# A change to a kernel

A Trainium2 kernel in raw Bass. Each change is traced through the code before it is run; then its result is given, and at the end why.

## The inputs

The reference program's inputs, by name, type and shape:

~~~text
x: float32 [6250, 128]
src: int32 [106250]
dst: int32 [106250]
edge_attr_3: float32 [106250, 3]
edge_attr_64: float32 [106250, 64]
edge_weight: float32 [106250]
L0_gnn_virt_h: float32 [1, 128]
L0_gnn_virt_edge_index: int32 [2, 1]
L0_gnn_Wq: float32 [128, 128]
L0_gnn_bq: float32 [128]
L0_gnn_Wk: float32 [128, 128]
L0_gnn_bk: float32 [128]
L0_gnn_Wv: float32 [128, 128]
L0_gnn_bv: float32 [128]
L1_gnn_W1n: float32 [128, 128]
L1_gnn_b1n: float32 [128]
L1_gnn_W2n: float32 [128, 128]
L1_gnn_b2n: float32 [128]
L1_gnn_W1e: float32 [64, 128]
L1_gnn_b1e: float32 [128]
L1_gnn_W2e: float32 [128, 128]
L1_gnn_b2e: float32 [128]
L1_gnn_gin_eps: float32 []
L1_gnn_rms_w: float32 [128]
L2_gnn_W_up0: float32 [32, 32]
L2_gnn_W_up1: float32 [32, 32]
L2_gnn_mlp_w0: float32 [8, 64]
L2_gnn_mlp_b0: float32 [64]
L2_gnn_mlp_w1: float32 [64, 64]
L2_gnn_mlp_b1: float32 [64]
L2_gnn_mlp_w2: float32 [64, 128]
L2_gnn_mlp_b2: float32 [128]
L2_gnn_W_out0: float32 [64, 32]
L2_gnn_W_out1: float32 [64, 32]
L3_gnn_W_src: float32 [128, 128]
L3_gnn_b_src: float32 [128]
L3_gnn_W_dst: float32 [128, 128]
L3_gnn_b_dst: float32 [128]
L3_gnn_W_v: float32 [128, 128]
L3_gnn_b_v: float32 [128]
~~~

## The kernel

This version passes the check below. Parts that the changes do not touch are left out, as marked.

~~~python
from contextlib import ExitStack
import concourse.bass as bass
from concourse import mybir
P = 128
N_NODES = 6250
N_EDGES = 106250
D = 128
BLOCK = 4
STREAMS = 4
X_TILES = 12
N_TILES = -(-N_NODES // P)
N_CHUNKS = -(-N_EDGES // P)
GROUP = 4
ROUND = 10
SPAN = 5
N_GROUPS = -(-(N_CHUNKS + N_TILES - 1) // (GROUP * ROUND)) * ROUND
N_ITEMS = GROUP * N_GROUPS
ITEM_TILES = -(-N_ITEMS // P)
ITEMS_PAD = ITEM_TILES * P
N_BLOCKS = -(-N_TILES // BLOCK)
LONG_ROUND, MSG_ROUND = 20, 16
LEAD0, LEAD2 = 7, 6
CHUNK_GROUPS = -(-N_CHUNKS // GROUP)
BEHIND = (N_TILES - 1 + GROUP - 1) // GROUP
# ... lines 25 to 28 left out
MUL, NB, RH = 32, 8, 64
SQ3 = 3.0 ** 0.5
AVG = 16.0
FAR = 1 << 20
STEP = 2.0 ** 106
# ... lines 34 to 37 left out
I32 = mybir.dt.int32
BF16 = mybir.dt.bfloat16
ALU = mybir.AluOpType
ACT = mybir.ActivationFunctionType
AX = mybir.AxisListType
DVE_ENGINE = mybir.EngineType.DVE
PE_ENGINE = mybir.EngineType.PE
# ... lines 45 to 50 stand in the diff
W2 = 256
W3 = 256
SIDE = 256
ACC_W = 3 * D
class Counter:
    def __init__(self, sem, by=1, base=0):
        self.sem, self.by, self.base, self.at, self.per, self.round = sem, by, base, 0, 0, 0
    def did(self, instruction):
        instruction.then_inc(self.sem, self.by)
        self.at += self.by
        return self, self.at
def wait(engine, *marks):
    last = {}
    for counter, at in marks:
        last[counter] = max(at, last.get(counter, 0))
    for counter, at in last.items():
        engine.wait_ge(counter.sem, counter.round * counter.per + (counter.base + at))
class Phase(ExitStack):
# ... lines 69 to 71 left out
    def sb(self, name, shape, dt=F32):
        return self.enter_context(self.nc.sbuf_tensor(f"{self.tag}_{name}", shape, dt))
    def sem(self, name):
        self.sems.append(self.nc.alloc_semaphore(f"{self.tag}_{name}"))
        return self.sems[-1]
    def end(self):
        self.earlier.extend(self.sems)
# ... lines 79 to 108 left out
def build(nc, a):
    PE, V, A, G, SP = nc.tensor, nc.vector, nc.scalar, nc.gpsimd, nc.sync
    ENGINES = (PE, V, A, G, SP)
    earlier, cleared = [], Counter(nc.alloc_semaphore("cleared"))
# ... lines 113 to 115 left out
    item_rows = dram("item_rows", [3, ITEMS_PAD], I32)
# ... lines 117 to 121 left out
    kv_t = dram("kv_t", [N_TILES * P, 2 * D])
    x1_t = dram("x1_t", [N_TILES * P, D + 1])
    up_t = dram("up_t", [N_TILES * P, D])
    fsv_t = dram("fsv_t", [N_TILES * P, 2 * D])
    def by_tile(table):
        return table.rearrange("(t p) d -> p t d", p=P)
    def carry(engine, sem):
        engine.sem_inc(sem, 1)
    def sb(ctx, name, shape, dt=F32):
        return ctx.enter_context(nc.sbuf_tensor(name, shape, dt))
    x = sb(root, "x", [P, N_TILES, D])
    acc = sb(root, "acc", [P, N_TILES, ACC_W])
    local = sb(root, "local", [P, ITEMS_PAD])
    src = sb(root, "src", [P, ITEMS_PAD + SPAN * GROUP], I32)
    inv_root_deg = sb(root, "inv_root_deg", [P, N_TILES])
    w_sdv, b_sdv = (sb(root, n, [P, 3 * D]) for n in ("w_sdv", "b_sdv"))
    src_c = sb(root, "src_c", [P, ITEM_TILES * P], I32)
    of_nodes = sb(root, "of_nodes", [P, 7, D])
    w2e, w1n, w2n, w_up, b2e, b2n, rms_w = (of_nodes[:, n, :] for n in range(7))
    w_out = sb(root, "w_out", [P, 2, D])
    b1n, eps1 = sb(root, "b1n", [P, 1]), sb(root, "eps1", [P, 1])
    ident = sb(root, "ident", [P, P])
    node_iota = sb(root, "node_iota", [P, P])
    ones_col = sb(root, "ones_col", [P, 1])
    tile_of = sb(root, "tile_of", [1, ITEMS_PAD], I32)
    node_step = sb(root, "node_step", [P, 1])
    banks = root.enter_context(nc.psum_tensor("banks", [P, 8, 512], F32))
    bank = [banks[:, i, :] for i in range(8)]
    def side(tiles):
        return acc[:, tiles, SIDE:SIDE + D]
    def vec_row(v):
        return v.rearrange("(a n) -> a n", a=1).to_broadcast([P, v.shape[0]])
    def vec_col(v):
        return v.rearrange("(n a) -> n a", a=1)
    def counters(ctx):
        return lambda name, by=1: Counter(ctx.sem(name), by)
    def tables(ctx, closing, loaded_x, loaded_qkv, made_ident, cleared_x, first_weights):
        w_qkv, b_qkv = first_weights
        make = counters(ctx)
        pe, v, act, g = make("pe"), make("v"), make("act"), make("g")
        dma = lambda name: make(name, 16)
        d_head, d_out, d_rows, d_tile, d_ints, d_chunks = (
            dma(n) for n in ("d_head", "d_out", "d_rows", "d_tile", "d_ints", "d_chunks"))
        firsts = sb(ctx, "firsts", [P, ITEM_TILES, 2], I32)
        lasts = sb(ctx, "lasts", [P, ITEM_TILES, 1], I32)
        m = v.did(V.memset(firsts[:], 0))
        m = v.did(V.memset(lasts[:], 0))
        wait(SP, m)
        whole = N_CHUNKS // P
        rest = N_CHUNKS - whole * P
        with nc.allow_non_contiguous_dma(reason="a few destinations of each chunk"):
            for to, cols in ((firsts, slice(0, 2)), (lasts, slice(P, P + 1))):
                of = a["int_rows"][:, cols]
# ... lines 175 to 182 stand in the diff
        for n, name in enumerate(("k", "v", "q")):
            A.dma_start(w_qkv[:, n * D:(n + 1) * D], a[f"L0_gnn_W{name}"]).then_inc(loaded_qkv, 16)
            A.dma_start(b_qkv[:, n * D:(n + 1) * D], vec_row(a[f"L0_gnn_b{name}"])).then_inc(loaded_qkv, 16)
        iota_i = sb(ctx, "iota_i", [P, ITEMS_PAD], I32)
        item_i = sb(ctx, "item_i", [P, ITEM_TILES], I32)
        m1 = g.did(G.iota(iota_i[:], pattern=[[1, ITEMS_PAD]], base=0, channel_multiplier=0))
        m2 = g.did(G.iota(item_i[:], pattern=[[P, ITEM_TILES]], base=0, channel_multiplier=1))
        ones, above = sb(ctx, "ones", [P, P]), sb(ctx, "above", [P, P])
        g.did(G.memset(ident[:], 0.0))
        g.did(G.memset(ones_col[:], 1.0))
        m3 = g.did(G.memset(ones[:], 1.0))
# ... lines 194 to 199 stand in the diff
        iota = sb(ctx, "iota", [P, ITEMS_PAD])
        item_no = sb(ctx, "item_no", [P, ITEM_TILES])
        wait(V, m1, m2)
        m_iota = v.did(V.tensor_copy(iota[:], iota_i[:]))
        m = v.did(V.tensor_copy(item_no[:], item_i[:]))
        v.did(V.tensor_copy(node_iota[:], iota_i[:, 0:P]))
        wait(V, m)
        v.did(V.tensor_scalar(node_step[:], item_no[:, 0:1], STEP, None, ALU.mult))
        yield V, 1.5
        tiles_i = sb(ctx, "tiles_i", [P, 3, ITEM_TILES], I32)
# ... lines 210 to 218 left out
        m = v.did(V.tensor_scalar(upto[:], tiles[:, 2, :], float(N_TILES - 1), 1.0, ALU.min, ALU.add))
        ma = v.did(V.memset(found_by[:, :, 0:1], 1.0))
        mb = v.did(V.scalar_tensor_tensor(out=found_by[:, :, 1:2], in0=tiles[:, 1, :].unsqueeze(2), scalar=-1.0,
                                          in1=tiles[:, 0, :].unsqueeze(2), op0=ALU.add, op1=ALU.subtract))
        mc = v.did(V.tensor_scalar(padding[:], item_no[:], float(N_CHUNKS), float(FAR), ALU.is_ge, ALU.mult))
        wait(V, m)
        m = v.did(V.tensor_tensor(count[:], upto[:], tiles[:, 1, :], ALU.subtract))
# ... lines 226 to 230 left out
        m_upto = v.did(V.tensor_tensor(upto[:], upto[:], count[:], ALU.subtract))
# ... lines 232 to 235 left out
        before = sb(ctx, "before", [P, ITEM_TILES])
# ... lines 237 to 241 left out
        for k in range(ITEM_TILES):
            yield V, 0.6
            m = v.did(V.tensor_scalar(hit[:, k, :], iota[:], before[:, k:k + 1], None, ALU.is_ge))
        yield PE, 6.0
        wait(PE, m, ma, mb)
        for n in range(ITEM_TILES):
            for k in range(ITEM_TILES):
                m = PE.matmul(bank[7][:, 2 * n:2 * n + 2], hit[:, k, n * P:(n + 1) * P], found_by[:, k, :],
                              start=(k == 0), stop=(k == ITEM_TILES - 1))
# ... lines 251 to 259 stand in the diff
        wait(V, m)
# ... lines 261 to 327 stand in the diff
            yield A, 0.7
            wait(A, m)
            copied[n % 2] = act.did(A.activation((local, src)[k][:, lo * P:hi * P], to, ACT.Copy))
        yield A, 1.0
        wait(A, rows_in)
        m = act.did(A.activation(rows_f[:], rows_i[:], ACT.Copy))
        for n, lo in enumerate((0, 4)):
            hi = min(lo + 4, ITEM_TILES)
            to = bank[6 + n][:, 0:(hi - lo) * P]
            yield PE, 1.0
            wait(PE, m, copied[n])
            for q in range(lo, hi):
                mt = PE.transpose(to[:, (q - lo) * P:(q - lo + 1) * P], rows_f[:, q, :], ident[:])
# ... lines 341 to 343 left out
            copied[n] = act.did(A.activation(src_c[:, lo * P:hi * P], to, ACT.Copy))
        yield V, 1.2
        wait(V, m_near)
        m_reset = v.did(V.tensor_tensor(reset[:], near[:, :, 0:P], near[:, :, 1:], ALU.subtract))
        v.did(V.memset(src[:, ITEMS_PAD:], 0))
        yield SP, 0.9
# ... lines 350 to 355 stand in the diff
    class Stream:
        def __init__(self, ctx, number, n_streams):
            self.ctx, self.number = ctx, number
            self.pe, self.v, self.act, self.g = (Counter(ctx.sem(f"{n}{number}")) for n in ("pe", "v", "act", "g"))
            self.out = Counter(ctx.sem(f"out{number}"), 16)
            self.small = self.sb("small", [P, 5, BLOCK])
            self.stats = self.sb("stats", [P, BLOCK, 6])
            self.mean_var = self.sb("mean_var", [P, BLOCK, 2])
            self.n_banks = 2 if n_streams <= STREAMS else 1
            self.bank = [bank[self.n_banks * number + n % self.n_banks] for n in range(2)]
        def sb(self, name, shape, dt=F32):
            return self.ctx.sb(f"{name}{self.number}", shape, dt)
        def start(self, block):
            self.first = block * BLOCK
            self.size = min(BLOCK, N_TILES - self.first)
            self.own = slice(self.first, self.first + self.size)
# ... lines 372 to 374 left out
        def enter(self, engine):
            if engine not in self.entered:
                self.entered.append(engine)
                wait(engine, *self.last_block)
        def rows_are_out(self, engine):
            wait(engine, *self.last_out)
        def flat(self, n):
            return self.bank[n][:, 0:self.size * P]
        def wide(self, n):
            return self.flat(n).rearrange("p (t d) -> p t d", d=P)
        def transpose(self, of, to, n, ready=()):
            yield PE, 0.14 * self.size
            self.enter(PE)
            wait(PE, *ready)
            for j in range(self.size):
                m = PE.transpose(self.bank[n][:, j * P:(j + 1) * P], of(j), ident[:])
            m = self.pe.did(m)
            yield A, 0.6
            self.enter(A)
            wait(A, m)
            return self.act.did(A.activation(sliced(to, self), self.wide(n), ACT.Copy))
        def project(self, pairs, n, ready):
            yield PE, 0.25 * self.size * len(pairs)
            wait(PE, *ready)
# ... lines 399 to 403 left out
        def inverse_root(self, of, factor, eps, ready):
            col, root_of = (self.small[:, n, 0:self.size] for n in (0, 1))
            yield V, 0.15
            wait(V, *ready)
            m = self.v.did(V.tensor_scalar(col, of, factor, eps, ALU.mult, ALU.add))
            yield A, 0.25
            self.enter(A)
# ... lines 411 to 415 left out
        def layernorm(self, z, to, ready):
            yield V, 0.35 * self.size
            wait(V, *ready)
            for j in range(self.size):
                m = self.v.did(V.bn_stats(self.stats[:, j, :], z[:, j, :]))
            wait(V, m)
            for j in range(self.size):
                m = self.v.did(V.bn_aggr(self.mean_var[:, j, :], self.stats[:, j, :]))
            m = yield from self.inverse_root(self.mean_var[:, 0:self.size, 1], 1.0, LN_EPS, [m])
            wait(V, m)
            m = self.v.did(V.scalar_tensor_tensor(out=self.small[:, 4, 0:self.size], in0=self.mean_var[:, 0:self.size, 0],
                                                  scalar=-1.0, in1=self.small[:, 0, 0:self.size], op0=ALU.mult,
                                                  op1=ALU.mult))
            yield A, 0.4 * self.size
            self.rows_are_out(A)
            wait(A, m)
            for j in range(self.size):
                m = self.act.did(A.activation(to(j), z[:, j, :], ACT.Identity, scale=self.small[:, 0, j:j + 1],
                                              bias=self.small[:, 4, j:j + 1]))
            return m
        def project3(self, xt, ready, w, bias, first, rest):
            done = []
            for j in range(self.size):
                ps = self.bank[j % 2]
                yield PE, 0.7
                before = 2 * (j - self.n_banks)
                wait(PE, *(ready if before < 0 else done[before:before + 2]))
                m = self.pe.did(PE.matmul(ps[:, 0:3 * D], xt[:, j, :], w, start=True, stop=True))
                yield V, 0.7
                if j == 0:
                    self.enter(V)
                    self.rows_are_out(V)
                wait(V, m)
# ... lines 449 to 455 stand in the diff
                    k.start(b)
                    yield from steps()
            def age(s):
                return chained[s].first if chained[s] else -1
            streams = [Stream(ctx, s, n_streams) for s in range(n_streams)]
            chained = [None] * bool(also) + streams
            closing = []
            chains = ([also(ctx, closing)] if also else []) + [blocks(k, make(k)) for k in streams]
            upcoming = [next(chain) for chain in chains]
            chain_free, engine_free = [0.0] * bool(also) + [begin] * n_streams, {e: 0.0 for e in ENGINES}
            while any(upcoming):
                at, _, s = min((max(chain_free[s], engine_free[step[0]]), age(s), s)
                               for s, step in enumerate(upcoming) if step)
                engine, weight = upcoming[s]
# ... lines 470 to 475 stand in the diff
            for e in ENGINES:
                wait(e, *closing)
            ctx.end()
    def spread(col, width=D):
# ... lines 480 to 491 stand in the diff
            def steps():
                yield PE, 0.1
                if k.first == 0:
                    PE.wait_ge(made_ident, 1)
                    PE.wait_ge(loaded_qkv, 96)
                for n in range(k.first // X_TILES, (k.first + k.size - 1) // X_TILES + 1):
                    PE.wait_ge(loaded_x[n], 16)
# ... lines 499 to 513 stand in the diff
            zs = k.sb("zs", [P, 2, BLOCK, HEADS0])
            def by_head(t):
                return t.rearrange("p t (h c) -> p t h c", h=HEADS0)
            def steps():
                deg, inv = k.small[:, 2, 0:k.size], inv_root_deg[:, k.own]
                yield V, 0.6
                k.enter(V)
                m = k.v.did(V.tensor_scalar(zs[:, 0, 0:k.size], acc[:, k.own, D:D + HEADS0], 1e-6, None, ALU.add))
                mb = k.v.did(V.tensor_scalar(deg, acc[:, k.own, D + HEADS0], 1.0, None, ALU.max))
                wait(V, m)
                m = k.v.did(V.reciprocal(zs[:, 1, 0:k.size], zs[:, 0, 0:k.size]))
                yield A, 0.25
                k.enter(A)
                wait(A, mb)
                ma = k.act.did(A.activation(k.small[:, 3, 0:k.size], deg, ACT.Sqrt))
                yield V, 0.7
                wait(V, m)
                m = k.v.did(V.tensor_tensor(by_head(sliced(z, k)), by_head(acc[:, k.own, 0:D]),
                                            zs[:, 1, 0:k.size].unsqueeze(3).to_broadcast([P, k.size, HEADS0, HDIM0]),
                                            ALU.mult))
                yield G, 1.4
                k.enter(G)
                wait(G, m)
                m = k.g.did(G.tensor_tensor(sliced(z, k), sliced(z, k), x[:, k.own, :], ALU.add))
                yield V, 0.4
                k.rows_are_out(V)
                wait(V, ma)
                mr = k.v.did(V.reciprocal(inv, k.small[:, 3, 0:k.size]))
                wait(V, mr)
                k.v.did(V.tensor_copy(t1[:, 0:k.size, 0:1], inv.unsqueeze(2)))
                m = yield from k.layernorm(z, lambda j: x[:, k.first + j, :], [m])
                yield G, 1.4
                k.rows_are_out(G)
                wait(G, m)
                m = k.g.did(G.tensor_tensor(t1[:, 0:k.size, 1:], x[:, k.own, :], tiles_of(b2e[:], k.size), ALU.add))
                yield A, 0.4 * k.size
                wait(A, m, mr)
                for j in range(k.size):
                    m = k.act.did(A.activation(t1[:, j, 1:], t1[:, j, 1:], ACT.Copy,
                                               scale=inv_root_deg[:, k.first + j:k.first + j + 1]))
                yield SP, 0.4
                wait(SP, m, (k.v, k.v.at))
                k.out.did(SP.dma_start(by_tile(x1_t)[:, k.own, :], sliced(t1, k)))
            return steps
        node_phase("after0", make, 7)
    def after1():
        def make(k):
            h, ht, z, xb, sq = (k.sb(n, [P, BLOCK, D]) for n in ("h", "ht", "z", "xb", "sq"))
            t2 = k.sb("t2", [P, BLOCK, D])
            def steps():
# ... lines 564 to 569 left out
                ready = yield from k.transpose(lambda j: acc[:, k.first + j, D:W1], ht, 0)
# ... lines 571 to 580 left out
                ready = yield from k.transpose(lambda j: h[:, j, :], ht, 0, [m])
                yield PE, 1.0
                wait(PE, ready)
# ... lines 584 to 587 left out
                m = k.act.did(A.activation(sliced(h, k).rearrange("p t d -> p (t d)"), k.flat(1), ACT.Relu,
                                           bias=b1n[:]))
# ... lines 590 to 609 left out
                ready = yield from k.transpose(lambda j: x[:, k.first + j, :], ht, 1, [m])
# ... lines 611 to 620 left out
    def after2():
        def make(k):
            ht, ht2, z = (k.sb(n, [P, BLOCK, D]) for n in ("ht", "ht2", "z"))
            t3 = k.sb("t3", [P, BLOCK, 2 * D])
            def steps():
# ... lines 626 to 637 left out
                ready = yield from k.transpose(lambda j: x[:, k.first + j, :], ht, 1, [m])
                done = yield from k.project3(ht, [ready], w_sdv[:], b_sdv, lambda j: t3[:, j, :],
                                             lambda j: side(k.first + j))
                yield SP, 0.4
                wait(SP, *done)
# ... lines 643 to 645 left out
    def after3():
# ... lines 647 to 649 left out
        def inverses(ctx, closing):
            make = counters(ctx)
# ... lines 652 to 657 left out
            ready = [act.did(A.activation(side(own), acc[:, own, 0:D], ACT.Ln, bias=tiny[:])) for own in blocks]
# ... lines 659 to 663 left out
        def make(k):
# ... lines 665 to 700 left out
    class EdgePass:
        def __init__(self, ctx, table, width, sums, slots=ROUND, fixed=(), sels=SPAN, own=0, turns=2, cleared=False,
                     source=src, half=SPAN, groups=N_GROUPS, reuse=ROUND, sel=None,
                     rows=None):
            self.ctx, self.sb, self.sem, self.table, self.sums = ctx, ctx.sb, ctx.sem, table, sums
# ... lines 706 to 717 left out
            self.s_rows = [self.sem(f"rows{u}") for u in range(slots)]
# ... lines 719 to 724 left out
            for to, of in fixed:
                SP.dma_start(to, of).then_inc(self.s_load, 16)
            self.loads = 16 * len(fixed)
            self.cleared = cleared
            if not cleared:
                V.memset(acc[:, :, 0:sums], 0.0).then_inc(self.zeroed, 1)
            if fixed:
                for e in (PE, V, A):
                    e.wait_ge(self.s_load, self.loads)
# ... lines 734 to 744 left out
        def gather(self, g, s_free, s_ahead=None, lead=0):
# ... lines 746 to 758 left out
            for i in range(GROUP):
                at = (g.u % self.per_round) * GROUP + i
                index = self.index[:, at:at + 1] if from_ring else self.source[:, g.n * GROUP + i:g.n * GROUP + i + 1]
                G.indirect_dma_start(out=self.rows[:, u, i, 0:self.width], out_offset=None, in_=self.table,
                                     in_offset=bass.IndirectOffsetOnAxis(ap=index, axis=0)
# ... lines 764 to 768 left out
        def have_rows(self, engine, g):
            engine.wait_ge(self.s_rows[g.at(self.slots)], (g.turn(self.slots) + 1) * 64)
# ... lines 771 to 779 left out
        def selector(self, in_place=False):
            away = None if in_place else self.sb("away", [P, GROUP, P])
            s_away = self.sem("away")
            def distance(g):
# ... lines 784 to 788 left out
                to = self.place_of_sel(g) if in_place else away
                for i in range(GROUP):
                    m = A.activation(to[:, i, :], node_iota[:], ACT.Abs,
                                     bias=local[:, ds(g.n * GROUP + i, 1)], scale=-1.0)
# ... lines 793 to 814 left out
        def add(self, i, s_scaled=None):
            def stage(g):
# ... lines 817 to 827 left out
                elif not self.cleared:
                    V.wait_ge(self.zeroed, 1)
                to = acc[:, ds(self.tiles_to[i], 1), 0:self.sums]
                V.tensor_tensor(to, to, bank[n_bank][:, col:col + self.sums].unsqueeze(1), ALU.add
                                ).then_inc(self.s_added[i], 1)
            return stage
        def tiles(self, g, engine):
            _, tiles = nc.values_load_multi_w_load_instructions(
                tile_of[0:1, ds(g.n * GROUP, GROUP)], engines=(engine,), min_val=0, max_val=N_TILES - 1,
                skip_runtime_bounds_check_because=CLIPPED)
            return tiles
        def run(self, stages, stored=()):
            pipeline(nc, stages, self.per_round, self.rounds)
            self.ctx.clear_earlier()
            cleared.did(G.drain())
            for e in ENGINES:
# ... lines 844 to 846 left out
                e.wait_ge(cleared.sem, cleared.at)
                e.wait_ge(self.s_added[GROUP - 1], N_GROUPS)
                carry(e, self.s_carry)
            self.ctx.end()
    def quad(b, width=P):
        return bank[b][:, 0:GROUP * width].rearrange("p (i d) -> p i d", i=GROUP)
    def of_chunks(stage):
# ... lines 854 to 860 stand in the diff
            clip = ps.sb("clip", [P, 2, GROUP * HEADS0])
            msg = ps.sb("msg", [P, SPAN, GROUP, W0])
            s_q, s_prod, s_dots, s_clip, s_score, s_msg, ones = (
                ps.sem(n) for n in ("q", "prod", "dots", "clip", "score", "msg", "ones"))
            near = ps.sb("near", [P, SPAN, GROUP, P + 1])
            apart, sel_t = ps.sb("apart", [P, GROUP, P]), ps.sb("sel_t", [P, 2, GROUP, P])
            minus_node = ps.sb("minus_node", [P, 1])
            s_near, s_kept = [ps.sem(f"near{u}") for u in range(SPAN)], [ps.sem(f"kept{u}") for u in range(2)]
            s_t, s_apart, ready = (ps.sem(n) for n in ("t", "apart", "ready"))
            distance, at_zero = ps.selector()
            V.tensor_scalar(minus_node[:], node_step[:], -1.0 / STEP, None, ALU.mult).then_inc(ready, 1)
            A.wait_ge(ready, 1)
            V.memset(msg[:, :, :, W0 - 1], 1.0).then_inc(ones, 1)
            PE.wait_ge(ones, 1)
            def gather(g):
# ... lines 876 to 878 left out
                SP.dma_start(near[:, g.at(SPAN)].rearrange("p i e -> p (i e)"),
                             near_d[ds(g.n, 1), :].to_broadcast([P, GROUP * (P + 1)])).then_inc(s_near[g.at(SPAN)], 16)
            def turn(g):
# ... lines 882 to 884 left out
                A.activation(apart[:], near[:, g.at(SPAN), :, 1:], ACT.Abs, bias=minus_node[:], scale=1.0 / STEP
# ... lines 886 to 890 left out
                A.activation(sel_t[:, g.r2], apart[:], ACT.Relu, bias=ones_col[:], scale=-1.0).then_inc(s_t, 1)
# ... lines 892 to 895 left out
            def queries_to_edges(g):
# ... lines 897 to 900 left out
                for i in range(GROUP):
                    m = PE.matmul(bank[B_Q[g.r2]][:, i * P:(i + 1) * P], sel_t[:, g.r2, i, :],
                                  side(ds(tiles[i], 1)).rearrange("p a d -> p (a d)"),
                                  start=True, stop=True)
                m.then_inc(s_q, 1)
            def products(g):
# ... lines 907 to 910 left out
                V.tensor_tensor(prod[:], ps.row(g)[:, :, 0:D], quad(B_Q[g.r2]), ALU.mult
# ... lines 912 to 918 left out
            def score(g):
# ... lines 920 to 926 left out
                of = clip[:, g.r2, :].rearrange("p (i h) -> p i h", i=GROUP)
                A.activation(msg[:, g.at(SPAN), :, D:D + HEADS0], of, ACT.Exp, scale=0.25)
                if g.old(2):
                    A.wait_ge(s_msg, g.upto(-2))
                A.activation(scores(g), of, ACT.Exp, scale=0.25).then_inc(s_score, 1)
            def scores(g):
                return bank[B_S[g.r2]][:, 0:GROUP * HEADS0].rearrange("p (i h) -> p i h", i=GROUP)
            def message(g):
                V.wait_ge(s_score, g.upto(0))
                V.tensor_tensor(msg[:, g.at(SPAN), :, 0:D].rearrange("p i (h c) -> p i h c", c=HDIM0),
                                ps.row(g)[:, :, D:2 * D].rearrange("p i (h c) -> p i h c", c=HDIM0),
                                scores(g).unsqueeze(3).to_broadcast([P, GROUP, HEADS0, HDIM0]),
                                ALU.mult).then_inc(s_msg, 1)
            def sums(g):
                PE.wait_ge(s_msg, g.upto(0))
                PE.wait_ge(ps.s_sel, g.upto(0))
                ps.scatter(g, lambda i: [(0, msg[:, g.at(SPAN), i, :])])
            raw = ps.sb("raw", [P, 2, MUL])
            loads = [(w_sdv[:, n * D:(n + 1) * D], a[f"W_{name}_t"]) for n, name in enumerate(("src", "v", "dst"))]
            loads += [(b_sdv[:, n * D:(n + 1) * D], vec_row(a[f"L3_gnn_b_{name}"])) for n, name in enumerate(("src", "v", "dst"))]
            loads += [(w2e[:], a["L1_gnn_W2e"]), (w1n[:], a["L1_gnn_W1n"]), (w2n[:], a["L1_gnn_W2n"]),
                      (b2e[:], vec_row(a["L1_gnn_b2e"])), (b2n[:], vec_row(a["L1_gnn_b2n"])),
                      (rms_w[:], vec_row(a["L1_gnn_rms_w"])), (b1n[:], vec_col(a["L1_gnn_b1n"])),
                      (eps1[:], a["gin_eps"].to_broadcast([P, 1])), (w_up[0:MUL, 0:MUL], a["L2_gnn_W_up0"])]
            loads += [(w_up[MUL + c:P:3, MUL + MUL * c:2 * MUL + MUL * c], a["L2_gnn_W_up1"]) for c in range(3)]
            loads += [(raw[rows, half, :], a[f"L2_gnn_W_{of}"]) for rows, half, of in (
                (slice(0, 2 * MUL), 0, "out0"), (slice(2 * MUL, P), 0, "out1"),
                (slice(0, 2 * MUL), 1, "out1"), (slice(2 * MUL, P), 1, "out1"))]
            s_w, s_made = ps.sem("w"), ps.sem("made")
            def load_weights(g):
                if isinstance(g.n, int):
                    for to, of in loads[2 * g.n:2 * g.n + 2]:
                        SP.dma_start(to, of).then_inc(s_w, 16)
            def make_weights(g):
                if not isinstance(g.n, int) or g.n != ROUND + 2:
                    return
                V.wait_ge(s_w, 16 * len(loads))
                V.tensor_scalar(w_up[:], w_up[:], MUL ** -0.5, None, ALU.mult).then_inc(s_made, 1)
                V.tensor_scalar(eps1[:], eps1[:], 1.0, None, ALU.add).then_inc(s_made, 1)
                scale = (2 * MUL) ** -0.5 / AVG
                V.tensor_scalar(w_out[0:2 * MUL, 0, 0:MUL], raw[0:2 * MUL, 0, :], scale, None, ALU.mult).then_inc(s_made, 1)
                for c, (lo, half) in enumerate(((2 * MUL, 0), (0, 1), (2 * MUL, 1))):
                    for row, factor in ((lo, scale * SQ3), (lo + MUL, scale)):
                        V.tensor_scalar(w_out[row:row + MUL, half, MUL + c:P:3], raw[row:row + MUL, half, :], factor,
                                        None, ALU.mult).then_inc(s_made, 1)
            ps.run([(0, gather), (2, queries_to_edges), (5, sums), (6, ps.add(0)), (4, message),
                    (6, ps.add(1)), (3, products), (6, ps.add(2)), (3, dot), (6, ps.add(3)), (3, score),
                    (2, keep), (1, turn), (3, distance), (3, at_zero), (0, load_weights), (0, make_weights)],
                   [(s_w, 16 * len(loads)), (s_made, 9), *((sem, N_GROUPS // 2 * 16) for sem in s_kept)])
    def edges1():
        with Phase(nc, "e1", earlier) as ctx:
            w1 = ctx.sb("w1", [ED + 1, D])
            slot_of = ctx.sb("slot", [1, ITEMS_PAD], I32)
            ATTRS = 4
            sel = side(slice(0, 8)).rearrange("p (s i) e -> p s i e", i=GROUP)
            attr = side(slice(8, 24))[0:ED + 1].rearrange("p (s i) e -> p s i e", i=GROUP)
            floats, squares, emb = side(slice(24, 28)), side(slice(28, 31)), side(slice(31, 39))
            norm, clipped, inside = (acc[:, t, SIDE:SIDE + D] for t in (39, 40, 41))
            ps = EdgePass(ctx, x1_t, D + 1, W1, own=D, sels=2, sel=sel, slots=LONG_ROUND, source=src_c, half=LONG_ROUND // 2,
                          groups=CHUNK_GROUPS, reuse=LONG_ROUND - BEHIND, fixed=
                          [(w1[0:ED, :], a["L1_gnn_W1e"]),
                           (w1[ED:ED + 1, :], a["L1_gnn_b1e"].rearrange("(a n) -> a n", a=1)),
                           (slot_of[:], item_rows[1:2, :])])
            SP.wait_ge(ps.s_load, ps.loads)
# ... lines 991 to 1017 left out
            def weighted(g):
                A.wait_ge(s_h, g.upto(0))
                ps.have_rows(A, g)
                for i in range(GROUP):
                    m = A.activation(ps.row(g)[:, i, D + 1:], bank[B_H[g.r2]][:, i * P:(i + 1) * P], ACT.Relu,
                                     scale=ps.row(g)[:, i, 0:1])
                m.then_inc(s_relu, 1)
            def sums(g):
                _, slots = nc.values_load_multi_w_load_instructions(
# ... lines 1027 to 1038 left out
            def radial(g):
# ... lines 1040 to 1055 left out
                for j in range(NB):
                    me = act.did(A.activation(emb[:, j, :], clipped, ACT.Square, scale=float(1 - NB),
                                              bias=node_iota[:, j:j + 1]))
# ... lines 1059 to 1090 left out
    def edges2():
        with Phase(nc, "e2", earlier) as ctx:
# ... lines 1093 to 1144 left out
            def silu1(g):
# ... lines 1146 to 1148 left out
                A.activation(h1[:, g.r2, :], hidden_bank(g, 0), ACT.Silu, bias=b0[:]).then_inc(s_silu1, 1)
# ... lines 1150 to 1154 left out
            def silu2(g):
# ... lines 1156 to 1158 left out
                for h in range(2):
                    units = slice(h * RH, (h + 1) * RH)
                    m = A.activation(h2[0:RH, g.r2, h * 2 * P:(h + 1) * 2 * P], hidden_bank(g, 1)[units, :], ACT.Silu,
                                     bias=b1[units, :])
# ... lines 1163 to 1181 left out
            def by_direction(g):
# ... lines 1183 to 1185 left out
                V.tensor_tensor(u_c, vectors(g), direction(g), ALU.mult).then_inc(s_u_c, 1)
# ... lines 1187 to 1212 left out
            def sums(g):
                _, slots = nc.values_load_multi_w_load_instructions(
# ... lines 1215 to 1225 left out
    def edges3():
        with Phase(nc, "e3", earlier) as ctx:
# ... lines 1228 to 1245 left out
            s_rise, s_shrink, s_gap, s_first, s_f, s_scaled, start, s_heads, spread_heads = (
                ps.sem(n) for n in ("rise", "shrink", "gap", "first", "f", "scaled", "start", "heads", "spread_heads"))
# ... lines 1248 to 1251 left out
            V.tensor_scalar(minus[:], ident[:], -1.0, None, ALU.mult).then_inc(start, 1)
# ... lines 1253 to 1261 left out
            V.tensor_scalar(firsts[:], bank[B_F][:, 0:N_GROUPS], 1.0 / STEP, None, ALU.mult).then_inc(start, 1)
# ... lines 1263 to 1295 left out
            def take(g):
# ... lines 1297 to 1299 left out
                A.activation(logit[:, g.at(SPAN), :], bank[B_A[g.r2]], ACT.Copy).then_inc(s_taken, 1)
            def leaky(g):
                V.wait_ge(s_taken, g.upto(0))
                V.scalar_tensor_tensor(out=logit[:, g.at(SPAN), :], in0=bank[B_A[g.r2]], scalar=0.2,
                                       in1=logit[:, g.at(SPAN), :], op0=ALU.mult, op1=ALU.max).then_inc(s_l, 1)
# ... lines 1305 to 1326 left out
            def shrinks(g):
# ... lines 1328 to 1330 left out
                A.activation(rise[:], top_before(g), ACT.Relu, bias=top[:, g.at(SPAN), 0:1], scale=-1.0).then_inc(s_rise, 1)
# ... lines 1332 to 1334 left out
                A.activation(shrink[:, g.r2:g.r2 + 1], rise[:], ACT.Exp, scale=-1.0).then_inc(s_shrink, 1)
# ... lines 1336 to 1344 left out
            def factors(g):
# ... lines 1346 to 1348 left out
                PE.transpose(bank[B_F][:, 0:D], at_first[:, g.r2, :], ident[:]).then_inc(s_f, 1)
            def scaled(g):
# ... lines 1351 to 1354 left out
                to = acc[:, ds(ps.tiles_to[0], 1), 0:W3].rearrange("p a (k d) -> p (a k) d", k=2)
# ... lines 1356 to 1373 left out
            def message(g):
                V.wait_ge(s_exp, g.upto(0))
                values = ps.row(g)[:, :, D:2 * D]
                V.tensor_tensor(values, values, quad(B_D[g.r2]), ALU.mult).then_inc(s_msg, 1)
# ... lines 1378 to 1403 left out
def kernel(**inputs):
# ... lines 1405 to 1413 left out
    dst = get("dst")
# ... lines 1415 to 1435 left out
~~~

## The check

Each version is built for the chip and then run in the instruction-level simulator with its race detector on. The run must end, and the outputs must be finite and agree with the reference within bounds. A version can fail by a data race, a semaphore race, a deadlock, NaN or inf, wrong values, a read of memory that it has not written, or a refusal by the build. The simulator fills memory that was never written with NaN and refuses most reads of bytes that still belong to an earlier tile.

## Change 1, to the kernel above

~~~diff
--- before.py
+++ after.py
@@ -45,6 +45,7 @@
 SP_ENGINE = mybir.EngineType.SP
 ds = bass.ds
 HAND_OVER = 0.15
+TO_INT = 1.5 * 2.0 ** 23
 CLIPPED = "the setup clips tiles and chunks to their tables"
 W0 = 128 + HEADS0 + 1
 W1 = 2 * D
@@ -175,8 +176,8 @@
                 d_head.did(SP.dma_start(to[:, 0:whole, :], of[0:whole * P, :].rearrange("(q p) k -> p q k", p=P)))
                 heads_in = d_head.did(SP.dma_start(to[0:rest, whole, :], of[whole * P:N_CHUNKS, :]))
         for lo, sem in zip(range(0, FULL_TILES, X_TILES), loaded_x):
-            SP.dma_start(x[:, lo:lo + X_TILES, :],
-                         a["x"][lo * P:(lo + X_TILES) * P, :].rearrange("(t p) d -> p t d", p=P)).then_inc(sem, 16)
+            (SP if lo else A).dma_start(x[:, lo:lo + X_TILES, :], a["x"][lo * P:(lo + X_TILES) * P, :]
+                                        .rearrange("(t p) d -> p t d", p=P)).then_inc(sem, 16)
         G.memset(x[:, FULL_TILES:, :], 0.0).then_inc(cleared_x, 1)
         SP.wait_ge(cleared_x, 1)
         SP.dma_start(x[0:REST, FULL_TILES, :], a["x"][FULL_TILES * P:N_NODES, :]).then_inc(loaded_x[-1], 16)
@@ -194,6 +195,7 @@
         wait(G, m3)
         G.affine_select(out=ident[:], in_=ident[:], compare_op=ALU.not_equal, fill=1.0,
                         base=0, pattern=[[-1, P]], channel_multiplier=1).then_inc(made_ident, 1)
+        g.did(G.memset(acc[:, :, 0:W0], 0.0))
         m_above = g.did(G.affine_select(out=above[:], in_=ones[:], compare_op=ALU.is_gt, fill=0.0,
                                         base=0, pattern=[[1, P]], channel_multiplier=-1))
         cleared = [g.did(G.memset(to[:], 0.0)) for to in (w_up, w_out)]
@@ -251,9 +253,11 @@
         m = pe.did(m)
         found = sb(ctx, "found", [P, ITEM_TILES, 2])
         chunk, tile = (sb(ctx, n, [P, ITEM_TILES]) for n in ("chunk", "tile"))
-        item_tab = sb(ctx, "item_tab", [P, 4, ITEM_TILES], I32)
+        chunk_i = sb(ctx, "chunk_i", [P, ITEM_TILES], I32)
+        row_tab = sb(ctx, "row_tab", [P, 3, ITEM_TILES])
+        row_i = sb(ctx, "row_i", [3 * ITEM_TILES, P], I32)
         wraps = sb(ctx, "wraps", [P, 2, ITEM_TILES])
-        tile_base = sb(ctx, "tile_base", [P, ITEM_TILES])
+        tile_base, near_base = (sb(ctx, n, [P, ITEM_TILES]) for n in ("tile_base", "near_base"))
         yield V, 1.0
         wait(V, m)
         m = v.did(V.tensor_copy(found[:].rearrange("p q k -> p (q k)"), bank[7][:, 0:2 * ITEM_TILES]))
@@ -261,67 +265,68 @@
         ma = v.did(V.tensor_scalar(chunk[:], found[:, :, 0], -1.0, None, ALU.add))
         mb = v.did(V.tensor_tensor(tile[:], found[:, :, 1], item_no[:], ALU.add))
         wait(V, ma, mb)
-        v.did(V.tensor_copy(item_tab[:, 1, :], chunk[:]))
-        v.did(V.tensor_scalar(item_tab[:, 0, :], tile[:], float(N_TILES - 1), None, ALU.min))
-        m_tab = v.did(V.tensor_scalar(tile_base[:], tile[:], float(P), None, ALU.mult))
-        m = v.did(V.memset(wraps[:], 0.0))
-        wait(V, m)
+        m_chunk = v.did(V.tensor_copy(chunk_i[:], chunk[:]))
+        v.did(V.tensor_scalar(row_tab[:, 0, :], tile[:], float(N_TILES - 1), None, ALU.min))
+        v.did(V.tensor_scalar(tile_base[:], tile[:], -float(P), None, ALU.mult))
+        m_bases = v.did(V.tensor_scalar(near_base[:], tile[:], -float(P) * STEP, None, ALU.mult))
         for n, slots in enumerate((LONG_ROUND * GROUP, MSG_ROUND * GROUP)):
-            for wrap in range(slots, N_CHUNKS, slots):
-                m = v.did(V.scalar_tensor_tensor(out=wraps[:, n], in0=chunk[:], scalar=float(wrap), in1=wraps[:, n],
-                                                 op0=ALU.is_ge, op1=ALU.add))
-                wait(V, m)
-            m_slots = v.did(V.scalar_tensor_tensor(out=item_tab[:, 2 + n, :], in0=wraps[:, n], scalar=float(-slots),
-                                                   in1=chunk[:], op0=ALU.mult, op1=ALU.add))
+            m = v.did(V.tensor_scalar(wraps[:, n], chunk[:], 1.0 / slots, 0.5 / slots - 0.5, ALU.mult, ALU.add))
+            wait(V, m)
+            m = v.did(V.tensor_scalar(wraps[:, n], wraps[:, n], TO_INT, None, ALU.add))
+            wait(V, m)
+            m = v.did(V.tensor_scalar(wraps[:, n], wraps[:, n], TO_INT, None, ALU.subtract))
+            wait(V, m)
+            m_rows = v.did(V.scalar_tensor_tensor(out=row_tab[:, 1 + n, :], in0=wraps[:, n], scalar=float(-slots),
+                                                  in1=chunk[:], op0=ALU.mult, op1=ALU.add))
         ints = sb(ctx, "ints", [P, ITEM_TILES, 2 * P + 2], I32)
         rows_i, rows_f = (sb(ctx, n, [P, ITEM_TILES, P], t) for n, t in (("rows_i", I32), ("rows_f", F32)))
         m = g.did(G.memset(rows_i[:], 0))
         yield G, 9.0
-        wait(G, m_tab)
+        wait(G, m_chunk)
         for q in range(ITEM_TILES):
             ints_in = d_ints.did(G.indirect_dma_start(
                 out=ints[:, q, :], out_offset=None, in_=a["int_rows"],
-                in_offset=bass.IndirectOffsetOnAxis(ap=item_tab[:, 1, q:q + 1], axis=0)))
+                in_offset=bass.IndirectOffsetOnAxis(ap=chunk_i[:, q:q + 1], axis=0)))
         yield SP, 0.8
         wait(SP, m)
         d_chunks.did(SP.dma_start(rows_i[:, 0:N_CHUNKS // P, :], a["int_rows"][0:N_CHUNKS // P * P, P + 2:]
                                 .rearrange("(q p) e -> p q e", p=P)))
         rows_in = d_chunks.did(SP.dma_start(rows_i[0:N_CHUNKS % P, N_CHUNKS // P, :],
                                           a["int_rows"][N_CHUNKS // P * P:N_CHUNKS, P + 2:]))
-        yield SP, 5.0
-        wait(SP, m_tab, m_slots)
-        with nc.allow_non_contiguous_dma(reason="a small table, once"):
-            d_tile.did(SP.dma_start(item_rows[0, :].rearrange("(q p) -> p q", p=P), item_tab[:, 0, :]))
-            for n in (1, 2):
-                m = d_tile.did(SP.dma_start(item_rows[n, :].rearrange("(q p) -> p q", p=P), item_tab[:, 1 + n, :]))
-        wait(SP, m)
-        tile_in = d_rows.did(SP.dma_start(tile_of[:], item_rows[0:1, :]))
-        dst = sb(ctx, "dst", [P, ITEM_TILES, P + 2])
+        yield PE, 0.3
+        wait(PE, m_rows)
+        m = pe.did(PE.transpose(bank[6][0:3 * ITEM_TILES, 0:P], row_tab[:].rearrange("p n q -> p (n q)"), ident[:]))
+        yield A, 0.3
+        wait(A, m)
+        m_row = act.did(A.activation(row_i[:], bank[6][0:3 * ITEM_TILES, 0:P], ACT.Copy))
+        yield SP, 0.5
+        wait(SP, m_row)
+        rows_out = d_tile.did(SP.dma_start(item_rows.rearrange("n (q p) -> (n q) p", p=P), row_i[:]))
         by_item = sb(ctx, "by_item", [P, 2, ITEM_TILES, P])
         near = sb(ctx, "near", [P, ITEM_TILES, P + 1])
         reset = sb(ctx, "reset", [P, ITEM_TILES, P], BF16)
-        yield V, 2.2
-        wait(V, ints_in)
-        mb = v.did(V.tensor_copy(dst[:], ints[:, :, 0:P + 2]))
-        ms = v.did(V.tensor_copy(by_item[:, 1], ints[:, :, P + 2:]))
-        yield V, 2.8
-        wait(V, mb)
+        yield A, 1.0
+        wait(A, ints_in)
+        ms = act.did(A.activation(by_item[:, 1], ints[:, :, P + 2:], ACT.Copy))
+        yield A, 2.6
+        wait(A, m_bases)
         for q in range(ITEM_TILES):
-            m_near = v.did(V.tensor_scalar(near[:, q, :], dst[:, q, 0:P + 1], tile_base[:, q:q + 1], STEP,
-                                           ALU.subtract, ALU.mult))
-            m = v.did(V.tensor_scalar(by_item[:, 0, q, :], dst[:, q, 1:P + 1], tile_base[:, q:q + 1], None,
-                                      ALU.subtract))
-        m_items = m
+            m_items = act.did(A.activation(by_item[:, 0, q, :], ints[:, q, 1:P + 1], ACT.Identity,
+                                           bias=tile_base[:, q:q + 1]))
+        yield A, 2.6
+        for q in range(ITEM_TILES):
+            m_near = act.did(A.activation(near[:, q, :], ints[:, q, 0:P + 1], ACT.Identity,
+                                          bias=near_base[:, q:q + 1], scale=STEP))
         yield SP, 0.5
         wait(SP, m_near)
         d_out.did(SP.dma_start(near_d.rearrange("g (i e) -> (g i) e", i=GROUP)
                                .rearrange("(q p) e -> p q e", p=P), near[:]))
-        copied = [None, None]
+        copied = [m_row, m_row]
         for n, (k, lo) in enumerate(((1, 0), (0, 0), (1, 4), (0, 4))):
             hi = min(lo + 4, ITEM_TILES)
             to = bank[6 + n % 2][:, 0:(hi - lo) * P]
             yield PE, 1.0
-            wait(PE, m_items, ms, *([copied[n % 2]] if n >= 2 else []))
+            wait(PE, m_items, ms, copied[n % 2])
             for q in range(lo, hi):
                 m = PE.transpose(to[:, (q - lo) * P:(q - lo + 1) * P], by_item[:, k, q, :], ident[:])
             m = pe.did(m)
@@ -350,6 +355,9 @@
         wait(SP, m_reset)
         d_out.did(SP.dma_start(reset_d.rearrange("g (i e) -> (g i) e", i=GROUP)
                                .rearrange("(q p) e -> p q e", p=P), reset[:]))
+        yield SP, 0.3
+        wait(SP, rows_out)
+        tile_in = d_rows.did(SP.dma_start(tile_of[:], item_rows[0:1, :]))
         closing += [(d_out, d_out.at), tile_in, *cleared, *copied]
     def sliced(t, k):
         return t[:, 0:k.size]
@@ -449,7 +457,25 @@
                 done.append(self.v.did(V.tensor_tensor(first(j), ps[:, 0:2 * D], bias[:, 0:2 * D], ALU.add)))
                 done.append(self.v.did(V.tensor_tensor(rest(j), ps[:, 2 * D:3 * D], bias[:, 2 * D:3 * D], ALU.add)))
             return done
-    def node_phase(tag, make, n_streams=STREAMS, also=None, begin=0.0):
+        def project2(self, xt, ready, w, bias, to):
+            done = []
+            for j in range(0, self.size, 2):
+                n = min(2, self.size - j)
+                ps = self.bank[1 - j // 2 % 2]
+                yield PE, 0.45 * n
+                wait(PE, *ready)
+                for k in range(n):
+                    m = PE.matmul(ps[:, k * 2 * D:(k + 1) * 2 * D], xt(j + k), w, start=True, stop=True)
+                m = self.pe.did(m)
+                yield V, 0.35 * n
+                if j == 0:
+                    self.enter(V)
+                    self.rows_are_out(V)
+                wait(V, m)
+                done.append(self.v.did(V.tensor_tensor(to[:, j:j + n, :], ps[:, 0:n * 2 * D].rearrange("p (t d) -> p t d", t=n),
+                                                       tiles_of(bias, n), ALU.add)))
+            return done
+    def node_phase(tag, make, n_streams=STREAMS, also=None, begin=0.0, late=None):
         with Phase(nc, tag, earlier) as ctx:
             def blocks(k, steps):
                 for b in range(k.number, N_BLOCKS, n_streams):
@@ -470,6 +496,10 @@
                 engine_free[engine] = at + weight
                 chain_free[s] = at + weight + HAND_OVER
                 upcoming[s] = next(chains[s], None)
+            if late:
+                for e in (PE, V):
+                    wait(e, *[(c, c.at) for k in streams for c in (k.pe, k.v, k.act)])
+                late(ctx)
             for k in streams:
                 for e in ENGINES:
                     wait(e, *[(c, c.at) for c in (k.pe, k.v, k.act, k.g, k.out) if c.at])
@@ -480,12 +510,27 @@
         return col.unsqueeze(2).to_broadcast([P, col.shape[1], width])
     def tiles_of(row, n):
         return row.unsqueeze(1).to_broadcast([P, n, row.shape[1]])
+    def project_own(ctx, w, bias):
+        pe, v = Counter(ctx.sem("pe_own")), Counter(ctx.sem("v_own"))
+        done = []
+        for b in range(N_BLOCKS):
+            own = slice(b * BLOCK, min((b + 1) * BLOCK, N_TILES))
+            n = own.stop - own.start
+            to = bank[b % 6][:, 0:n * P]
+            if b >= 6:
+                wait(PE, done[b - 6])
+            for j in range(n):
+                m = PE.matmul(to[:, j * P:(j + 1) * P], side(own.start + j), w, start=True, stop=True)
+            m = pe.did(m)
+            wait(V, m)
+            done.append(v.did(V.tensor_tensor(side(own), to.rearrange("p (t d) -> p t d", t=n), tiles_of(bias, n), ALU.add)))
+        wait(PE, done[-1])
     def project0():
         loaded_x = [nc.alloc_semaphore(f"loaded_x{n}") for n in range(FULL_TILES // X_TILES + 1)]
         loaded_qkv, made_ident, cleared_x = (nc.alloc_semaphore(n) for n in ("loaded_qkv", "made_ident", "cleared_x"))
         first_weights = []
         def make(k):
-            xt, kv = k.sb("xt", [P, BLOCK, D]), k.sb("kv", [P, BLOCK, 2 * D])
+            kv = k.sb("kv", [P, BLOCK, 2 * D])
             if not first_weights:
                 first_weights.extend(k.sb(n, [P, 3 * D]) for n in ("w_qkv", "b_qkv"))
             w_qkv, b_qkv = first_weights
@@ -499,15 +544,15 @@
                 if k.first == 0:
                     yield V, 0.1
                     V.wait_ge(loaded_qkv, 96)
-                ready = yield from k.transpose(lambda j: x[:, k.first + j, :], xt, 0)
-                done = yield from k.project3(xt, [ready], w_qkv[:], b_qkv, lambda j: kv[:, j, :],
-                                             lambda j: side(k.first + j))
+                ready = yield from k.transpose(lambda j: x[:, k.first + j, :], side(k.own), 0)
+                done = yield from k.project2(lambda j: side(k.first + j), [ready], w_qkv[:, 0:2 * D], b_qkv[:, 0:2 * D], kv)
                 yield SP, 0.4
                 wait(SP, *done)
                 k.out.did(SP.dma_start(by_tile(kv_t)[:, k.own, :], sliced(kv, k)))
             return steps
         node_phase("proj0", make, 3, lambda ctx, closing: tables(ctx, closing, loaded_x, loaded_qkv, made_ident, cleared_x,
-                                                        first_weights), 10.0)
+                                                        first_weights), 6.0,
+                   lambda ctx: project_own(ctx, first_weights[0][:, 2 * D:], first_weights[1][:, 2 * D:]))
     def after0():
         def make(k):
             z, t1 = k.sb("z", [P, BLOCK, D]), k.sb("t1", [P, BLOCK, D + 1])
@@ -854,7 +899,7 @@
         return lambda g: None if isinstance(g.n, int) and g.n >= CHUNK_GROUPS else stage(g)
     def edges0():
         with Phase(nc, "e0", earlier) as ctx:
-            ps = EdgePass(ctx, kv_t, 2 * D, W0)
+            ps = EdgePass(ctx, kv_t, 2 * D, W0, cleared=True)
             B_Q, B_S = (4, 5), (6, 7)
             prod = ps.sb("prod", [P, GROUP, D])
             dots = ps.sb("dots", [P, GROUP * HEADS0])
~~~

### Trace

1. Hunks in order.
 - `TO_INT` constant.
 - The first `x` load moves to the A queue and increments `loaded_x[0]`.
 - G gains `memset(acc[:, :, 0:W0])`.
 - `item_tab` becomes `chunk_i`, `row_tab` [128,3,7] and `row_i` [21,128]; `near_base` is new.
 - The wrap loop becomes rounding arithmetic.
 - Row numbers go through PE (`bank[6]`) and A to `item_rows`.
 - `by_item` and `near` move from V to A, `copied` starts as `m_row`, and `tile_in` moves to the end.
 - `project2`, `late` and `project_own` are new (banks 0 to 5, `pe_own`, `v_own`); `xt` is replaced by `side`.
 - `begin` goes from 10 to 6, and `edges0` uses `cleared=True`.

2. Sizes: N_TILES 49, N_CHUNKS 831, N_GROUPS 220, ITEM_TILES 7, ITEMS_PAD 896, N_BLOCKS 13. The last block has one tile.

3. First load: the loop has lo 0, 12, 24, 36. Only lo=0 goes to A, and each semaphore still receives 16. Nothing else writes those tiles in this phase. Closed.

4. Memset of `acc`: columns 0 to 136, while `side` is 256 to 383, so they are disjoint. Does V's first add in `edges0` follow it? `closing` holds `*cleared`, later marks on the same `g` counter, so their values count the memset too, and every engine waits for `closing`. With `cleared=True` the `zeroed` wait is skipped consistently.

5. Wraps: with slots 80, chunk 0 gives -0.494, rounding to 0; 79 gives 0.494, so 0; 80 gives 0.506, so 1; 830 gives 9.88, so 10, and 830-800=30. That is a floor. Each dependent V step has `wait(V, m)` before it. Chunk was ordered by `wait(V, ma, mb)`.

6. Transpose of rows: input [128,21], output `bank[6][0:21, 0:128]`, partition n*7+q. `"n (q p) -> (n q) p"` has strides 896 = 7*128, so the merge is legal and the order agrees. `ident` is read by PE: has PE waited on `made_ident`? Stream 0's first step is placed at about 6, while the table chain reaches the transpose only after weights of 4.2, 6.0, 1.0 and 9.0 and more, so the wait precedes it in PE's program.

7. Bank 7: V reads it into `found`; PE rewrites it at n=1. `wait(PE, m_rows)` names a later V mark, so the read is finished. Bank 6 is guarded by `copied[0] = m_row`.

8. `by_item` and `near` on A: `wait(A, ints_in)` needs all seven gathers, 112. `wait(A, m_bases)` covers both base tables by count. Signs: the base is negated and added; `near` is dst*2^106 - tile*2^113, the old value with exact powers of two. PE takes `m_items, ms`; SP and V take `m_near`. `tile_in` follows `wait(SP, rows_out)` and is in `closing`.

9. `project2`: three streams own two banks each. j=0 uses bank 1 and j=2 uses bank 0. Each has 2*256 = 512 fp32, one bank exactly. Bank 0 held the transpose, which A has read, since PE waits `ready`. The lone tile uses n=1. Start flags clear bits only, and no sum is continued. The next block enters through `last_block`, whose assignment is left out but which served the old bank reuse too.

10. `project_own`: PE and V first wait all streams' `pe`, `v` and `act`, so banks 0 to 5 and the transposed `x` in `side` are settled. Block 6 reuses bank 0 after `done[0]`. V overwrites `side(own)` only after that block's matmul mark. The final `wait(PE, done[-1])` orders PE's query reads in `edges0`.

11. Who else must know that `project_own` ended? The phase closes with waits by every engine on `(k.pe, k.v, k.act, k.g, k.out)` and on `closing`. `pe_own` and `v_own` are in neither list. V waits each PE mark and PE waits the last V mark, but A, G and SP never wait on either.

12. What does `project_own` still read then? `first_weights[0][:, 2 * D:]` and `first_weights[1][:, 2 * D:]`, that is `w_qkv` and `b_qkv`. They are created by `k.sb` inside the `proj0` Phase, so their bytes are released when the Phase closes and `edges0` may place its tensors there.

13. Where do those bytes lie, if the space is reused from the bottom? Three streams take about 208 B each (about 624), `kv0` takes 4096, then `w_qkv` is about 4720 to 6256 and `b_qkv` about 6256 to 7792. The q parts are near 5744 to 6256 and 7280 to 7792. In `edges0` the EdgePass tensors come first. Its rows are 10 slots of 4*256*4 = 4096 B, so with rows at the bottom slot 1 covers 4096 to 8192, holding both q parts. The allocation order (lines 706 to 717) is left out.

14. Does anything order the new writers? A is ordered: `A.wait_ge(ready, 1)` depends on V's `minus_node`, after V's own projection. G is different: its `indirect_dma_start` into `self.rows` for the first trips has no reason to wait for a free slot, since all ten are new. The printed phase end gives G only stream and `closing` marks. SP likewise issues `near` loads with no tie to `v_own`. Queues on different engines run independently; the Trainium skill's architecture page says that they synchronise only through semaphores. So the gather of the first rows can write while PE reads `w_qkv` or V reads `b_qkv`.

15. Could another chain reach G? The old barrier covered every reader of phase tensors because all were counted by the streams or by `closing`, or were waited for by work that these count; the late stage is the only reader outside. `tile_in` and `k.out` may finish late and hide the overlap in time, but they are not ordered with the late matmuls. An unseen barrier in lines 69 to 71, 719 to 724 or 734 to 758 is possible; no printed line shows one.

16. The semaphore clears of `pe_own` happen after the edge pass, when G has followed V and PE through the row frees, so no clear hazard is apparent. Space falls: three `xt` (6 KiB) and `dst` (3.6 KB) go.

17. Weighing: arithmetic, banks and table order hold. The open place is the end of `project_own`: G and SP enter `edges0` without its marks, and the phase's weight tensors are given back. If the gather rows fall on them, the detector should report an unordered write against the PE or V read. The remaining doubt is the unseen allocation order; were an A-written tensor to cover those bytes, the version would pass. The forecast is a data race.

Verdict before the run: it fails with a data race (chance of passing: 39 in 100).

### Result

The version failed with a data race.

~~~text
RaceCondition: Single-core race (core 0)
WRITE(e0_rows) without proper synchronization with prior op READ(proj0_w_qkv0) which is PE instruction #203, but this WRITE is only synchronized with PE instructions through #171. The current op is SDMA packets on SWDGE queue 0 (qPoolDynamic) engines 0,1,2,3,4,5,6,7,8,9,10,11,12,13,14,15 (#12 on engine 0).
Prior Instruction I-699 :  PE Matmult out=[dt.float32@banks_set+896:[[4096, 128], [1, 128]]] in=[dt.float32@proj0_w_qkv0_set+256:[[384, 128], [1, 128]], dt.float32@acc_set+12160:[[18816, 128], [1, 128]]] start_tensor_calc=True stop_tensor_calc=True tile_size=(128, 128) tile_position=(0, 0)  update:S[proj0_pe_own]++1
Current Instruction I-841 :  PL DMACopy out=[dt.float32@e0_rows_set+1280:[[10240, 128], [1, 256]]] in=[dt.float32@kv_t_set:[[256, 6272], [1, 256]], dt.int32@src_set+5:[[916, 128], [1, 1]], R[Pool_last_index_839]] queue=qPoolDynamic mode=Copy oob_is_err=True cce_op=AluOpType.bypass single_packet=False ant_dge_precooked=False  update:S[e0_rows1]+=16
~~~

## Trying a fix

Steps 11 to 14 found this fault. The read is a `project_own` matmul, PE #203, on `proj0_w_qkv0` at +256; the write is Pool's gather into `e0_rows` at +1280, slot 1, counted on `e0_rows1`. Pool's knowledge of PE ends at #171. The close needs the two `_own` marks.

~~~diff
--- before.py
+++ after.py
@@ -500,5 +500,5 @@
                 for e in (PE, V):
                     wait(e, *[(c, c.at) for k in streams for c in (k.pe, k.v, k.act)])
-                late(ctx)
+                closing.extend(late(ctx))
             for k in streams:
                 for e in ENGINES:
@@ -525,5 +525,5 @@
             wait(V, m)
             done.append(v.did(V.tensor_tensor(side(own), to.rearrange("p (t d) -> p t d", t=n), tiles_of(bias, n), ALU.add)))
-        wait(PE, done[-1])
+        return [(pe, pe.at), done[-1]]
     def project0():
         loaded_x = [nc.alloc_semaphore(f"loaded_x{n}") for n in range(FULL_TILES // X_TILES + 1)]
~~~

Every engine now waits for `pe_own` and `v_own` at 13 before `proj0` ends, so Pool and SP start `edges0` after the last reads of both weight tensors; PE keeps its wait through `closing`. No memory is added, and no mark depends on the close, so no deadlock arises. The added waits treat these semaphores like the streams' ones before they are cleared. A second fault hidden behind the first is the main doubt. Chance of passing: 85 in 100.

The patched version passed the check.

The run confirms that the closing waits on `pe_own` and `v_own` order the reported pair; the patched version was not run on a chip. The patch cures the fault. The `pe_own` wait is redundant: V waits for each matmul mark, so the last V mark covers them. The patch gives up the overlap of `project_own` with the entry of G and SP into `edges0`.

## Why change 1 failed

A phase's bytes may be given back only when each later write of those bytes is ordered after every earlier read of them: by a wait for the reader's mark, by a chain of waits or explicit drains that covers it, or by queue order where that suffices. The rule comes from the code and the Trainium skill: engines synchronise only through semaphores. In the kernel before change 1, the q product came from `project3` and was counted by the streams. In change 1 `project_own` counts on its own semaphores, which no closing wait names, so a chip could gather rows over weights still being read (not run).

The trace in hindsight. The forecast was right, and by the real cause. Steps 11 to 14 decided it. Recount: 3·208 + 4096 = 4720, so the weight's q part is roughly bytes 5744 to 6256 if rows start at about the same base; the reported write covers 5120 to 6144 of `e0_rows`, which agrees. Steps 13 and 15 rested on left-out lines, the allocation order and a possible unseen barrier; the result settles both for this pair. The `b_qkv` read by V in step 14 is likely kin, not named; the patched version orders it too, since every engine waits for the last `v_own` mark. SP's `near` loads in step 14 had no tie to `v_own`, but on the same assumption of a common base `e0_rows` (40960 bytes) holds all the released weight bytes, so `near` lies elsewhere and they are likely no second fault.

To carry over. When a stage with its own counters is added after a phase's streams, check that every engine that may write the phase's released bytes next, DMA queues included, is ordered after the stage's last reads, either by its last marks in the phase's closing waits, by another chain of waits or explicit drains that covers them, or by queue order where that suffices.
